# A change to a kernel

A Trainium2 kernel in raw Bass. Each change is traced through the code before it is run; then its result is given, and at the end why.

## The inputs

From the reference program:

~~~python
kernel_name = 'mk_adj_resnorm_d4_adj_r2_b6daa0'
~~~

The reference program's inputs, by name, type and shape:

~~~text
x: float32 [32, 256, 384]
adj: bool [32, 256, 256]
L0_gnn_W: float32 [12, 384, 32]
L0_gnn_b: float32 [32]
L0_gnn_w_src: float32 [12, 32, 1]
L0_gnn_w_dst: float32 [12, 32, 1]
L0_gnn_H_w: float32 [384, 384]
L0_gnn_H_b: float32 [384]
L1_gnn_Wq: float32 [384, 384]
L1_gnn_bq: float32 [384]
L1_gnn_Wk: float32 [384, 384]
L1_gnn_bk: float32 [384]
L1_gnn_Wv: float32 [384, 384]
L1_gnn_bv: float32 [384]
L1_gnn_Wf: float32 [384, 384]
L1_gnn_bf: float32 [384]
L2_gnn_Wq: float32 [384, 384]
L2_gnn_bq: float32 [384]
L2_gnn_Wk: float32 [384, 384]
L2_gnn_bk: float32 [384]
L2_gnn_Wv: float32 [384, 384]
L2_gnn_bv: float32 [384]
L2_gnn_Wf: float32 [384, 384]
L2_gnn_bf: float32 [384]
L3_gnn_Wq: float32 [384, 384]
L3_gnn_bq: float32 [384]
L3_gnn_Wk: float32 [384, 384]
L3_gnn_bk: float32 [384]
L3_gnn_Wv: float32 [384, 384]
L3_gnn_bv: float32 [384]
L3_gnn_Wf: float32 [384, 384]
L3_gnn_bf: float32 [384]
~~~

## The kernel

This version passes the check below. Parts that the changes do not touch are left out, as marked.

~~~python
import concourse.bass as bass
from concourse import mybir
from contextlib import ExitStack
F32 = mybir.dt.float32
F32R = mybir.dt.float32r
BF16 = mybir.dt.bfloat16
U8 = mybir.dt.uint8
ALU = mybir.AluOpType
ACT = mybir.ActivationFunctionType
P = 128
B, N, D = 32, 256, 384
NT = N // P
DC = D // P
HALVES = B // 2
UNROLLED = 5
EPS = 1e-5
GAT_HEADS, GAT_DIM = 12, 32
HEADS, HEAD_DIM = 6, 64
# ... lines 19 to 21 left out
BIG = 3e38
START = 4
def at(per_unit, half, u, n):
    return half * (2 * per_unit) + (u * per_unit + n + START)
def start(eng, *sems):
    for s in sems:
        eng.sem_inc(s, START)
def f32(ap):
    return ap.bitcast(F32)
def every_slot(eng, first, slot):
    last = first + (HALVES - 1)
# ... lines 33 to 41 left out
def behind(cur, prev, heads, j, lag):
    unit, h = (cur, j - lag) if j >= lag else (prev, j - lag + heads)
    return (*unit, h) if unit else None
def held(eng, sem, value, passed):
    eng.wait_ge(sem, value)
    eng.sem_inc(passed, 1)
def product(pe, out, a, b, first=True, last=True):
    pe.matmul(out, a[1], b[0], start=first, stop=False)
    pe.matmul(out, a[0], b[1], start=False, stop=False)
# ... lines 51 to 56 stand in the diff
    with ExitStack() as ctx:
        def sb(name, shape, dt=F32):
            return ctx.enter_context(nc.sbuf_tensor("g_" + name, shape, dt))
        def sem(name):
# ... lines 61 to 67 stand in the diff
        sd_hi, sd_lo = sb("sd_hi", [P, DC, P], F32R), sb("sd_lo", [P, DC, P], F32R)
        b_sb = sb("b", [P, D])
# ... lines 70 to 84 stand in the diff
        exps = sb("exps", [P, 4, NT, N])
        nmax = sb("nmax", [P, 2, GAT_HEADS, NT])
        sums = sb("sums", [P, 2, GAT_HEADS, NT])
        recs = sb("recs", [P, 2, GAT_HEADS, NT])
        pt_sb = sb("pt_copy", [P, PT_BUFS, NT, N])
        ct = [sb(f"ct{p}", [P, GROUPS, N]) for p in range(2)]
# ... lines 91 to 99 left out
        z_ps = [ctx.enter_context(nc.psum_tensor(f"g_z{i}", [P, NT, N], F32)) for i in range(2)]
        pt_ps = [ctx.enter_context(nc.psum_tensor(f"g_pt{i}", [P, NT, N], F32)) for i in range(2)]
        cx_ps = [ctx.enter_context(nc.psum_tensor(f"g_cx{i}", [P, 512], F32)) for i in range(2)]
        pj_ps = [ctx.enter_context(nc.psum_tensor(f"g_pj{i}", [P, 512], F32)) for i in range(2)]
        passed = sem("passed")
        x_loaded = [sem(f"x_loaded{p}") for p in range(2)]
        stored = [sem(f"stored{p}") for p in range(2)]
# ... lines 107 to 112 stand in the diff
        hi_copied = sem("hi_copied")
        pj_read = sem("pj_read")
        back_made, back_read = sem("back_made"), sem("back_read")
        scores, lrelu, maxed = sem("scores"), sem("lrelu"), sem("maxed")
        exped, inverted = sem("exped"), sem("inverted")
        transposed = sem("transposed")
        pt_even_read, pt_odd_read = sem("pt_even_read"), sem("pt_odd_read")
        pt_read = [pt_even_read, pt_odd_read]
        contexts, ctx_read, ctx_bias, ctx_min, ctx_exp, elu_done = (
            sem("contexts"), sem("ctx_read"), sem("ctx_bias"), sem("ctx_min"), sem("ctx_exp"), sem("elu_done"))
# ... lines 123 to 135 stand in the diff
        T_LAG, C_LAG = 2, 3
        def step(half, u, k):
            return at(STEPS, half, u, k)
        def reads(half, u, k):
            return at(len(READ_STEPS), half, u, READ_STEPS[k])
        def evictions(half, u, h):
            return at(GAT_HEADS // 2, half, u, h // 2 + 1)
        def pt_slot(u, h):
            return (GAT_HEADS * u + h) % PT_BUFS
        def pj_bank(k):
            return pj_ps[BANK[k]]
# ... lines 147 to 149 left out
        def _(sp):
# ... lines 151 to 154 left out
            def store(half, u):
                held(sp, ln_done, at(NT, half, u, NT), passed)
# ... lines 157 to 159 left out
            for tile, source in ((ident, ident_dram), (sel, sel_dram), (w_stage, w), (sd_stage, w_sd), (hb_stage, hb_rows)):
                sp.dma_start(tile[:], source).then_inc(consts_loaded, 16)
            sp.dma_start(b_sb[:, :], b_row.partition_broadcast(P)).then_inc(consts_loaded, 16)
            load(0, 1)
            load_att_weights(sp, att_w, 0, att_w_stage, att_w_loaded)
            def load_again(half, u):
                held(sp, x_used, at(1, half, u, 1), passed)
# ... lines 167 to 175 left out
            store(HALVES - 2, 1)
            store(HALVES - 1, 0)
            store(HALVES - 1, 1)
            for u in range(2):
# ... lines 180 to 192 stand in the diff
                pool.wait_ge(var_eps, at(1, half, u, 1))
                pool.tensor_tensor(rstd[:, :], var[:, :], half_neg[:, :], ALU.pow).then_inc(rstd_done, 1)
            def add_bias(half, u):
                for t in range(NT):
                    pool.wait_ge(back_read, at(NT, half, u, t + 1))
                    last = pool.tensor_tensor(cx[:, t, :], cx[:, t, :], b_sb[:, :], ALU.add)
                last.then_inc(ctx_bias, 1)
            def total(half, u):
                held(pool, gated, at(1, half, u, 1), passed)
                pool.tensor_tensor(mix[:, :, :], mix[:, :, :], residual[u][:, :, :], ALU.add).then_inc(summed, 1)
            def share_of_x(half, u):
                pool.wait_ge(summed, at(1, half, u, -1))
                held(pool, gate_done, at(NT, half, u, NT), passed)
                pool.tensor_scalar(residual[u][:, :, :], gate[u][:, :, :], -1.0, 3.0, ALU.mult, ALU.add).then_inc(x_share, 1)
                pool.wait_ge(x_share, at(1, half, u, 1))
                pool.tensor_tensor(residual[u][:, :, :], residual[u][:, :, :], x_sb[u][:, :, :], ALU.mult).then_inc(x_used, 1)
            def layer_norm(half, u):
                pool.wait_ge(stored[u], half * 16 + START)
                held(pool, rstd_done, at(1, half, u, 1), passed)
                for t in range(NT):
                    pool.tensor_scalar(out_sb[u][:, t, :], mix[:, t, :], mv[:, t, 0:1], rstd[:, t:t + 1], ALU.subtract, ALU.mult).then_inc(ln_done, 1)
            def slot(cur, nxt, prev):
                for j in range(GAT_HEADS):
                    if nxt and j == 2:
                        make_mask(*nxt, prev)
                    if cur and j == 4:
                        share_of_x(*cur)
                    if prev and j == 6:
# ... lines 221 to 230 stand in the diff
            start(act, pj_hi, lrelu, exped, pt_even_read, ctx_read, ctx_exp, gate_done)
            act.wait_ge(consts_loaded, 6 * 16)
            for m in range(2):
                act.activation(w_hi[:, m], w_stage[:, m], ACT.Identity).then_inc(w_hi_done, 1)
            act.activation(sd_hi[:, :, :], sd_stage[:, :, :], ACT.Identity).then_inc(w_hi_done, 1)
            act.activation(hb_hi[:, :], hb_stage[:, :], ACT.Identity).then_inc(w_hi_done, 1)
            act.wait_ge(w_hi_done, 4)
            act.activation(hb[0:32, :], hb_hi[0:32, :], ACT.Identity)
            act.activation(ones[:, :], hb_stage[:, 0:P], ACT.Identity, scale=0.0, bias=1.0).then_inc(hb_ready, 1)
            def hi_of_step(half, u, k, prev):
# ... lines 241 to 247 stand in the diff
                if prev:
                    act.wait_ge(contexts, at(GROUPS, *prev, GROUPS))
                act.activation(h_sb[u][:, t, :], ps[:, 0:D], ACT.Identity).then_inc(pj_hi, 1)
            def gate_tanh(half, u, k):
                t = 0 if k == G else 1
                act.wait_ge(x_used, at(1, half, u, -1))
                act.wait_ge(gated, at(1, half, u, -1))
                act.wait_ge(pj_made, step(half, u, k) + 1)
                act.activation(gate[u][:, t, :], pj_bank(k)[:, 0:D], ACT.Tanh, scale=0.5).then_inc(gate_done, 1)
            def slot(cur, nxt, prev):
                for j in range(GAT_HEADS):
                    if cur:
                        act.wait_ge(scores, at(GAT_HEADS, *cur, j + 1))
                        act.wait_ge(exped, at(GAT_HEADS, *cur, j - 2))
                        act.activation(v_sb[:, j % 3], z_ps[j % 2][:, :, :], ACT.Relu, scale=-0.8).then_inc(lrelu, 1)
                    if head := behind(cur, prev, GAT_HEADS, j, 1):
                        half, u, h = head
                        act.wait_ge(maxed, at(GAT_HEADS, half, u, h + 1))
                        act.wait_ge(transposed, at(GAT_HEADS, half, u, h - 3))
                        for t in range(NT):
                            last = act.activation(exps[:, h % 4, t, :], v_sb[:, h % 3, t, :], ACT.Exp, scale=-1.0,
                                                  bias=nmax[:, u, h, t:t + 1], accum_out=sums[:, u, h, t:t + 1])
                        last.then_inc(exped, 1)
                    if nxt and PLAN.get(j) in HI_STEPS:
                        hi_of_step(*nxt, PLAN[j], prev)
                    head = behind(cur, prev, GAT_HEADS, j, T_LAG)
                    if head and head[2] % 2 == 0:
                        half, u, h = head
                        act.wait_ge(transposed, at(GAT_HEADS, half, u, h + 1))
                        act.wait_ge(contexts, at(GROUPS, half, u, h // QUAD - 1))
                        act.activation(pt_sb[:, pt_slot(u, h)], pt_ps[0][:, :, :], ACT.Identity).then_inc(pt_even_read, 1)
                    head = behind(cur, prev, GAT_HEADS, j, C_LAG + 1)
                    if head and head[2] % QUAD == QUAD - 1:
                        half, u, h = head
# ... lines 282 to 284 left out
                        act.activation(ct[u][:, g, :], cx_ps[(GROUPS * u + g) % 2][:, 0:N], ACT.Identity).then_inc(ctx_read, 1)
                    if prev and j == 8:
                        act.wait_ge(ctx_min, at(1, *prev, 1))
                        act.activation(ce[:, :, :], ce[:, :, :], ACT.Exp).then_inc(ctx_exp, 1)
                    if nxt and PLAN.get(j) in (G, LAST):
                        gate_tanh(*nxt, PLAN[j])
            every_slot(act, 0, slot)
        @block.vector
# ... lines 293 to 301 stand in the diff
            dve.wait_ge(w_hi_done, 3)
            dve.tensor_tensor(sd_lo[:, :, :], sd_stage[:, :, :], f32(sd_hi[:, :, :]), ALU.subtract).then_inc(w_split, 1)
            dve.wait_ge(w_hi_done, 4)
            dve.tensor_tensor(hb[32:64, :], hb_stage[32:64, :], f32(hb_hi[32:64, :]), ALU.subtract).then_inc(w_split, 1)
            def lo_of_step(half, u, k):
                ps = pj_bank(k)
                if k in COPY_STEPS:
                    hi, lo, first = (xt_hi, xt_lo, X) if k < H else (tt_hi, tt_lo, TT)
                    cols = slice((k - first) * P, (k - first + 1) * P)
                    src = ps[:, 0:D].rearrange("p (c n) -> p c n", c=DC)
                    dve.wait_ge(pj_made, step(half, u, k) + 1)
                    dve.tensor_copy(hi[:, :, cols], src).then_inc(hi_copied, 1)
                    dve.wait_ge(hi_copied, at(len(COPY_STEPS), half, u, COPY_STEPS[k]))
# ... lines 315 to 323 stand in the diff
                dve.reciprocal(recs[:, u, :, :], sums[:, u, :, :]).then_inc(inverted, 1)
            def divide(half, u, t):
                dve.wait_ge(inverted, at(1, half, u, 1))
                dve.wait_ge(back_made, at(NT, half, u, t + 1))
                dve.tensor_tensor(cx[:, t, :].rearrange("p (h e) -> p h e", e=GAT_DIM),
                                  back_bank[:, 0:D].rearrange("p (h e) -> p h e", e=GAT_DIM),
                                  recs[:, u, :, t].unsqueeze(2).to_broadcast([P, GAT_HEADS, GAT_DIM]), ALU.mult).then_inc(back_read, 1)
            def elu_argument(half, u):
                dve.wait_ge(ctx_bias, at(1, half, u, 1))
                dve.tensor_scalar(ce[:, :, :], cx[:, :, :], 0.0, None, ALU.min).then_inc(ctx_min, 1)
            def elu_and_gate(half, u):
                dve.wait_ge(ctx_exp, at(1, half, u, 1))
                dve.scalar_tensor_tensor(cx[:, :, :], ce[:, :, :], -1.0, cx[:, :, :], ALU.add, ALU.max).then_inc(elu_done, 1)
                dve.wait_ge(elu_done, at(1, half, u, 1))
                dve.wait_ge(ln_done, at(NT, half, u, 0))
                dve.scalar_tensor_tensor(mix[:, :, :], gate[u][:, :, :], 1.0, cx[:, :, :], ALU.add, ALU.mult).then_inc(gated, 1)
            def statistics(half, u):
                dve.wait_ge(summed, at(1, half, u, 1))
                for t in range(NT):
                    dve.bn_stats(stats[:, t, :], mix[:, t, :]).then_inc(bn, 1)
                for t in range(NT):
                    held(dve, bn, at(NT, half, u, t + 1), passed)
                    dve.bn_aggr(mv[:, t, :], stats[:, t, :]).then_inc(aggr, 1)
            def slot(cur, nxt, prev):
                for j in range(GAT_HEADS):
                    if cur:
                        held(dve, lrelu, at(GAT_HEADS, *cur, j + 1), passed)
                        for t in range(NT):
                            last = dve.tensor_tensor_reduce(
                                out=v_sb[:, j % 3, t, :], in0=z_ps[j % 2][:, t, :], in1=v_sb[:, j % 3, t, :], scale=-1.0,
                                scalar=BIG, op0=ALU.add, op1=ALU.min, accum_out=nmax[:, cur[1], j, t:t + 1])
                        last.then_inc(maxed, 1)
                    if prev and j - 1 in BACK_PLAN:
                        divide(*prev, BACK_PLAN[j - 1])
                    if prev and j == 9:
                        elu_and_gate(*prev)
                    if nxt and PLAN.get(j) in READ_STEPS:
                        lo_of_step(*nxt, PLAN[j])
                    head = behind(cur, prev, GAT_HEADS, j, T_LAG)
                    if head and head[2] % 2 == 1:
                        half, u, h = head
                        dve.wait_ge(transposed, at(GAT_HEADS, half, u, h + 1))
# ... lines 366 to 374 left out
        @block.tensor
        def _(pe):
            start(pe, pj_made, back_made, scores, transposed, contexts)
            def make_step(half, u, k, chunks):
# ... lines 379 to 396 stand in the diff
                    for c in chunks:
                        last = pe.transpose(ps[:, c * P:(c + 1) * P], x_sb[u][:, t, c * P:(c + 1) * P], ident[:, :])
                elif k in (H, H + 1, G, LAST):
                    m = 0 if k in (H, H + 1) else 1
                    t = 0 if k in (H, G) else 1
                    rows = slice(t * P, (t + 1) * P)
                    for c in chunks:
                        last = product(pe, ps[:, 0:D], (xt_hi[:, c, rows], xt_lo[:, c, rows]), (w_hi[:, m, c, :], w_lo[:, m, c, :]),
                                       first=c == 0, last=m == 0 and c == DC - 1)
                    if m == 1 and DC - 1 in chunks:
                        last = pe.matmul(ps[:, 0:D], ones[:, :], hb[:, :], start=False, stop=True)
                elif k in (TT, TT + 1):
                    t = k - TT
                    for c in chunks:
                        last = pe.transpose(ps[:, c * P:(c + 1) * P], th[:, t, c * P:(c + 1) * P], ident[:, :])
                else:
                    for c in chunks:
                        last = product(pe, ps[:, 0:N], (sd_hi[:, c, :], sd_lo[:, c, :]), (tt_hi[:, c, :], tt_lo[:, c, :]),
# ... lines 415 to 417 left out
            def make_back(half, u, t, cur, nxt):
                if t == 0:
                    pe.wait_ge(ctx_read, at(GROUPS, half, u, GROUPS))
                    if nxt:
                        pe.wait_ge(pj_read, reads(*nxt, X + 1))
                    else:
                        pe.wait_ge(gate_done, at(NT, *(cur or (half, u)), NT))
                else:
                    pe.wait_ge(back_read, at(NT, half, u, t))
                for g in range(GROUPS):
                    last = pe.transpose(back_bank[:, g * P:(g + 1) * P], ct[u][:, g, t * P:(t + 1) * P], ident[:, :])
                last.then_inc(back_made, 1)
            def four_contexts(half, u, last_head):
# ... lines 431 to 434 left out
                for kt in range(NT):
                    for i in range(QUAD):
                        h = g * QUAD + i
                        cols = slice(h * GAT_DIM, (h + 1) * GAT_DIM)
                        last = pe.matmul(cx_ps[(GROUPS * u + g) % 2][i * GAT_DIM:(i + 1) * GAT_DIM, 0:N], h_sb[u][:, kt, cols], pt_sb[:, pt_slot(u, h), kt, :],
                                         start=kt == 0, stop=kt == NT - 1)
                last.then_inc(contexts, 1)
            def slot(cur, nxt, prev):
                for j in range(GAT_HEADS):
# ... lines 444 to 457 stand in the diff
                    if head := behind(cur, prev, GAT_HEADS, j, T_LAG):
                        half, u, h = head
                        pe.wait_ge(exped, at(GAT_HEADS, half, u, h + 1))
                        pe.wait_ge(pt_read[h % 2], evictions(half, u, h - 2))
                        for t in range(NT):
                            for kt in range(NT):
                                last = pe.transpose(pt_ps[h % 2][:, kt, t * P:(t + 1) * P], exps[:, h % 4, t, kt * P:(kt + 1) * P], ident[:, :])
                        last.then_inc(transposed, 1)
                    head = behind(cur, prev, GAT_HEADS, j, C_LAG)
                    if head and head[2] % QUAD == QUAD - 1:
                        four_contexts(*head)
                    if prev and j in BACK_PLAN:
                        make_back(*prev, BACK_PLAN[j], cur, nxt)
            pe.wait_ge(consts_loaded, 6 * 16)
            pe.wait_ge(consts_ready, 1)
# ... lines 473 to 475 left out
def attention_phase(nc, y, adj, w, b_col, b_row, ident_dram, w_stage, w_loaded):
# ... lines 477 to 479 left out
    with ExitStack() as ctx:
        def sb(name, shape, dt=F32):
            return ctx.enter_context(nc.sbuf_tensor("a_" + name, shape, dt))
        def sem(name):
            return ctx.enter_context(nc.semaphore("a_" + name))
        x_sb = [sb(f"x{p}", [P, NT, D]) for p in range(2)]
        adj_sb = [sb(f"adj{p}", [P, NT, N], U8) for p in range(2)]
        mask = [sb(f"mask{p}", [P, NT, N]) for p in range(2)]
# ... lines 488 to 490 left out
        ident = sb("ident", [P, P])
        half_neg = sb("half_neg", [P, NT])
        xt_hi, xt_lo = sb("xt_hi", [P, DC, N], F32R), sb("xt_lo", [P, DC, N], F32R)
        qk_hi = [sb(f"qk_hi{p}", [P, DC, 2, N], F32R) for p in range(2)]
        qk_lo = [sb(f"qk_lo{p}", [P, DC, 2, N], F32R) for p in range(2)]
        v_sb = [sb(f"v{p}", [P, NT, D]) for p in range(2)]
        logits = sb("logits", [P, 2, NT, N])
        probs = sb("probs", [P, 4, NT, N])
        nmax = sb("nmax", [P, 2, HEADS, NT])
        sums = sb("sums", [P, 2, HEADS, NT])
        recs = sb("recs", [P, 2, HEADS, NT])
        pt_sb = sb("pt_copy", [P, PT_BUFS, NT, N])
        ct_hi, ct_lo = sb("ct_hi", [P, DC, N], F32R), sb("ct_lo", [P, DC, N], F32R)
# ... lines 504 to 510 left out
        s_ps = [ctx.enter_context(nc.psum_tensor(f"a_s{i}", [P, NT, N], F32)) for i in range(2)]
        pt_ps = [ctx.enter_context(nc.psum_tensor(f"a_pt{i}", [P, NT, N], F32)) for i in range(2)]
        cx_ps = [ctx.enter_context(nc.psum_tensor(f"a_cx{i}", [P, 512], F32)) for i in range(2)]
        pj_ps = [ctx.enter_context(nc.psum_tensor(f"a_pj{i}", [P, 512], F32)) for i in range(2)]
        passed = sem("passed")
# ... lines 516 to 520 left out
        mask_ready, x_biased = sem("mask_ready"), sem("x_biased")
        pj_made = sem("pj_made")
        pj_hi = sem("pj_hi")
        pj_read = sem("pj_read")
        v_read = sem("v_read")
        back_made, back_read = sem("back_made"), sem("back_read")
        scores, maxed, exped = sem("scores"), sem("maxed"), sem("exped")
# ... lines 528 to 533 left out
        bn, aggr, var_eps, rstd_done, ln_done = sem("bn"), sem("aggr"), sem("var_eps"), sem("rstd_done"), sem("ln_done")
        X, C, VS = 0, 2, 5
        HI_STEPS = VS
        BACK_AT = VS + 1
        PLAN = {0: X, 2: C + 1, 3: C + 2, 4: VS}
        LATE_PLAN = {0: X + 1, 1: C, 5: VS + 1}
        BACK_PLAN, LATE_BACK_PLAN = {5: 1}, {4: 0}
        T_LAG, C_LAG = 2, 3
# ... lines 542 to 547 left out
        def evictions(half, u, h):
            return at(HEADS // 2, half, u, h // 2 + 1)
        def pt_slot(u, h):
            return (HEADS * u + h) % PT_BUFS
        def rows_of(s):
            return slice(s * HEAD_DIM, (s + 1) * HEAD_DIM)
# ... lines 554 to 561 left out
        def _(sp):
# ... lines 563 to 568 left out
            def store(half, pair, u):
                held(sp, ln_done, at(NT, half, u, NT), passed)
                sp.dma_start(samples(pair, u), out_sb[u][:, :, :]).then_inc(stored[u], 16)
            def load_again(half, u, pair):
                held(sp, x_biased, at(1, half, u, 1), passed)
# ... lines 574 to 589 left out
            sp.dma_start(ident[:, :], ident_dram).then_inc(ident_loaded, 16)
# ... lines 591 to 593 left out
            with sp.Fori(0, LAYERS - 1) as layer:
                held(sp, w_split, layer * 4 + 4, passed)
                held(sp, b_ready, layer + 1, passed)
# ... lines 597 to 603 left out
        def _(pool):
# ... lines 605 to 607 left out
            def make_mask(half, u, prev):
                if prev:
                    pool.wait_ge(maxed, at(HEADS, *prev, HEADS))
                held(pool, x_loaded[u], half * 32 + 32, passed)
                pool.tensor_scalar(mask[u][:, :, :], adj_sb[u][:, :, :], -1.0, -NEG * HEAD_DIM ** 0.5, ALU.add, ALU.mult).then_inc(mask_ready, 1)
# ... lines 613 to 618 left out
            def inverse_std(half, u, eps):
                held(pool, aggr, at(NT, half, u, NT), passed)
                pool.tensor_scalar(var[:, :], mv[:, :, 1], eps, None, ALU.add).then_inc(var_eps, 1)
                pool.wait_ge(var_eps, at(1, half, u, 1))
                pool.tensor_tensor(rstd[:, :], var[:, :], half_neg[:, :], ALU.pow).then_inc(rstd_done, 1)
            def layer_norm(half, u):
                pool.wait_ge(stored[u], half * 16 + START)
                held(pool, rstd_done, at(1, half, u, 1), passed)
                for t in range(NT):
                    pool.tensor_scalar(out_sb[u][:, t, :], mix[:, t, :], mv[:, t, 0:1], rstd[:, t:t + 1], ALU.subtract, ALU.mult).then_inc(ln_done, 1)
# ... lines 629 to 641 left out
        def _(act):
            start(act, pj_hi, v_read, exped, pt_even_read, ct_hi_done)
            def copy_v(half, u, t):
                act.wait_ge(pj_made, step(half, u, VS + t) + 1)
                act.wait_ge(contexts, at(DC, half, u, -DC))
                act.activation(v_sb[u][:, t, :], pj_bank(u, VS + t)[:, 0:D], ACT.Identity).then_inc(v_read, 1)
            def hi_of_step(half, u, k):
                ps = pj_bank(u, k)
                act.wait_ge(pj_made, step(half, u, k) + 1)
                if k < C:
                    cols = slice((k - X) * P, (k - X + 1) * P)
                    act.activation(xt_hi[:, :, cols], ps[:, 0:D].rearrange("p (c n) -> p c n", c=DC), ACT.Identity).then_inc(pj_hi, 1)
                else:
# ... lines 655 to 657 left out
                    last.then_inc(pj_hi, 1)
            def begin(layer):
                act.wait_ge(w_loaded, layer * 16 + 16)
                act.wait_ge(back_made, layer * (NT * B) + START)
                for m in range(4):
                    act.activation(w_hi[:, m], w_stage[:, m], ACT.Identity).then_inc(w_hi_done, 1)
                act.wait_ge(b_ready, layer + 1)
            def slot(cur, nxt, prev):
                for j in range(HEADS):
                    if nxt and j - 1 in LATE_PLAN:
                        hi_of_step(*nxt, LATE_PLAN[j - 1])
                    if head := behind(cur, prev, HEADS, j, 1):
                        half, u, h = head
                        i = (HEADS * u + h) % 4
                        act.wait_ge(maxed, at(HEADS, half, u, h + 1))
                        act.wait_ge(transposed, at(HEADS, half, u, h - 3))
# ... lines 674 to 681 left out
                    head = behind(cur, prev, HEADS, j, T_LAG)
                    if head and head[2] % 2 == 0:
                        half, u, h = head
                        act.wait_ge(transposed, at(HEADS, half, u, h + 1))
                        act.wait_ge(contexts, at(DC, half, u, h // 2 - 1))
                        act.activation(pt_sb[:, pt_slot(u, h)], pt_ps[0][:, :, :], ACT.Identity).then_inc(pt_even_read, 1)
                    head = behind(cur, prev, HEADS, j, C_LAG + 1)
                    if head and head[2] % 2 == 1:
# ... lines 690 to 693 left out
                        act.activation(ct_hi[:, c, :], cx_ps[(DC * u + c) % 2][:, 0:N], ACT.Identity, bias=bc[:, V, c:c + 1]).then_inc(ct_hi_done, 1)
# ... lines 695 to 698 left out
        def _(dve):
            start(dve, pj_read, back_read, maxed, inverted, normed, pt_odd_read, ct_split, bn, aggr)
            def lo_of_step(half, u, k):
                ps = pj_bank(u, k)
                dve.wait_ge(pj_hi, at(HI_STEPS, half, u, k + 1))
                if k < C:
                    cols = slice((k - X) * P, (k - X + 1) * P)
                    dve.tensor_tensor(xt_lo[:, :, cols], ps[:, 0:D].rearrange("p (c n) -> p c n", c=DC), f32(xt_hi[:, :, cols]), ALU.subtract).then_inc(pj_read, 1)
                else:
                    c = k - C
                    for m in (Q, K):
                        last = dve.scalar_tensor_tensor(qk_lo[u][:, c, m, :], ps[:, m * N:(m + 1) * N], bc[:, m, c:c + 1],
                                                        f32(qk_hi[u][:, c, m, :]), ALU.add, ALU.subtract)
                    last.then_inc(pj_read, 1)
            def normalise(half, u, h):
                dve.wait_ge(exped, at(HEADS, half, u, h + 1))
                dve.reciprocal(recs[:, u, h, :], sums[:, u, h, :]).then_inc(inverted, 1)
                dve.wait_ge(inverted, at(HEADS, half, u, h + 1))
                for t in range(NT):
                    last = dve.tensor_scalar(probs[:, (HEADS * u + h) % 4, t, :], probs[:, (HEADS * u + h) % 4, t, :], recs[:, u, h, t:t + 1], None, ALU.mult)
                last.then_inc(normed, 1)
            def begin(layer):
# ... lines 721 to 728 left out
                for m in range(4):
                    dve.wait_ge(w_hi_done, layer * 4 + m + 1)
                    dve.tensor_tensor(w_lo[:, m], w_stage[:, m], f32(w_hi[:, m]), ALU.subtract).then_inc(w_split, 1)
            def add_back(half, u, t):
                dve.wait_ge(x_biased, at(1, half, u, 1))
                dve.wait_ge(ln_done, at(NT, half, u, 0))
                dve.wait_ge(back_made, at(NT, half, u, t + 1))
                dve.tensor_tensor(mix[:, t, :], back_bank(u, t)[:, 0:D], residual[u][:, t, :], ALU.add).then_inc(back_read, 1)
            def statistics(half, u):
# ... lines 738 to 740 left out
                for t in range(NT):
                    held(dve, bn, at(NT, half, u, t + 1), passed)
                    dve.bn_aggr(mv[:, t, :], stats[:, t, :]).then_inc(aggr, 1)
            def slot(cur, nxt, prev):
                for j in range(HEADS):
                    if nxt and LATE_PLAN.get(j - 1) == X + 1:
                        lo_of_step(*nxt, X + 1)
                    if cur:
                        half, u = cur
                        if j == 0:
                            dve.wait_ge(mask_ready, at(1, half, u, 1))
                        dve.wait_ge(scores, at(HEADS, half, u, j + 1))
                        held(dve, exped, at(HEADS, half, u, j - 1), passed)
                        for t in range(NT):
                            last = dve.tensor_tensor_reduce(
                                out=logits[:, j % 2, t, :], in0=s_ps[j % 2][:, t, :], in1=mask[u][:, t, :], scale=-HEAD_DIM ** -0.5,
                                scalar=BIG, op0=ALU.add, op1=ALU.min, accum_out=nmax[:, u, j, t:t + 1])
                        last.then_inc(maxed, 1)
# ... lines 759 to 762 left out
                    if head := behind(cur, prev, HEADS, j, 1):
                        normalise(*head)
                    pair = behind(cur, prev, HEADS, j, C_LAG + 1)
                    if pair and pair[2] % 2 == 1:
# ... lines 767 to 769 left out
                        dve.scalar_tensor_tensor(ct_lo[:, c, :], cx_ps[(DC * u + c) % 2][:, 0:N], bc[:, V, c:c + 1], f32(ct_hi[:, c, :]),
                                                 ALU.add, ALU.subtract).then_inc(ct_split, 1)
# ... lines 772 to 775 left out
                    head = behind(cur, prev, HEADS, j, T_LAG)
                    if head and head[2] % 2 == 1:
                        half, u, h = head
                        dve.wait_ge(transposed, at(HEADS, half, u, h + 1))
# ... lines 780 to 785 left out
        def _(pe):
            def make_step(half, u, k, prev):
                ps = pj_bank(u, k)
                if k in (X, X + 1):
                    pe.wait_ge(v_read, at(NT, half, u, k - X - 1))
                    if k == X and prev:
                        pe.wait_ge(back_read, at(NT, *prev, 0))
                else:
                    pe.wait_ge(pj_read, at(HI_STEPS, half, u, k if k == C else k - 1))
                    if k == BACK_AT:
                        pe.wait_ge(back_read, at(NT, half, u, -3))
                if k < C:
                    t = k - X
                    pe.wait_ge(x_loaded[u], half * 32 + 32)
                    for c in range(DC):
                        last = pe.transpose(ps[:, c * P:(c + 1) * P], x_sb[u][:, t, c * P:(c + 1) * P], ident[:, :])
                elif k < VS:
                    cols = slice((k - C) * P, (k - C + 1) * P)
                    for m in (Q, K):
                        for c in range(DC):
                            last = product(pe, ps[:, m * N:(m + 1) * N], (w_hi[:, m, c, cols], w_lo[:, m, c, cols]), (xt_hi[:, c, :], xt_lo[:, c, :]),
                                           first=c == 0, last=c == DC - 1)
                else:
                    rows = slice((k - VS) * P, (k - VS + 1) * P)
                    for c in range(DC):
                        last = product(pe, ps[:, 0:D], (xt_hi[:, c, rows], xt_lo[:, c, rows]), (w_hi[:, V, c, :], w_lo[:, V, c, :]),
                                       first=c == 0, last=c == DC - 1)
                last.then_inc(pj_made, 1)
            def make_back(half, u, t, cur, nxt):
                if t == 0:
                    pe.wait_ge(ct_split, at(DC, half, u, DC))
                if nxt:
                    pe.wait_ge(pj_read, at(HI_STEPS, *nxt, HI_STEPS))
# ... lines 819 to 822 left out
                rows = slice(t * P, (t + 1) * P)
                for c in range(DC):
                    last = product(pe, back_bank(u, t)[:, 0:D], (ct_hi[:, c, rows], ct_lo[:, c, rows]), (w_hi[:, O, c, :], w_lo[:, O, c, :]),
                                   first=c == 0, last=c == DC - 1)
                last.then_inc(back_made, 1)
            def pair_of_scores(u, c):
                q, k = [[part[u][:, c, m, :] for part in (qk_hi, qk_lo)] for m in (Q, K)]
                for t in range(NT):
                    nodes = slice(t * P, (t + 1) * P)
# ... lines 832 to 834 left out
                for product_of_head in last:
                    product_of_head.then_inc(scores, 1)
            def pair_of_contexts(half, u, last_head):
                c = last_head // 2
                pe.wait_ge(pt_even_read, evictions(half, u, last_head - 1))
                pe.wait_ge(pt_odd_read, evictions(half, u, last_head))
                pe.wait_ge(v_read, at(NT, half, u, NT))
                pe.wait_ge(ct_split, at(DC, half, u, c - 1))
                for kt in range(NT):
                    for s in range(2):
                        h = 2 * c + s
                        last = pe.matmul(cx_ps[(DC * u + c) % 2][rows_of(s), 0:N], v_sb[u][:, kt, h * HEAD_DIM:(h + 1) * HEAD_DIM], pt_sb[:, pt_slot(u, h), kt, :],
                                         start=kt == 0, stop=kt == NT - 1)
                last.then_inc(contexts, 1)
# ... lines 849 to 851 left out
            def slot(cur, nxt, prev):
                for j in range(HEADS):
                    if cur and j % 2 == 0:
                        half, u = cur
                        if j == 0:
# ... lines 857 to 865 stand in the diff
                        make_back(*prev, BACK_PLAN[j], cur, nxt)
                    if head := behind(cur, prev, HEADS, j, T_LAG):
                        half, u, h = head
                        i = (HEADS * u + h) % 4
                        pe.wait_ge(normed, at(HEADS, half, u, h + 1))
                        pe.wait_ge(pt_read[h % 2], evictions(half, u, h - 2))
                        for t in range(NT):
# ... lines 873 to 878 stand in the diff
                        make_back(*prev, LATE_BACK_PLAN[j], cur, nxt)
            start(pe, pj_made, back_made, scores, transposed, contexts)
            pe.wait_ge(ident_loaded, 16)
            layers(pe, begin, slot)
def load_att_weights(sp, w, layer, w_stage, w_loaded):
    sp.dma_start(w_stage[:, :, :, :], w[bass.ds(layer, 1), :, :].rearrange("o p n -> p (o n)").rearrange("p (m c n) -> p m c n", m=4, c=DC)).then_inc(w_loaded, 16)
def build(nc, x, adj, gat_w, gat_sd, gat_b, gat_hb, att_w, att_b_col, att_b_row, ident, sel, y):
    with ExitStack() as ctx:
        w_stage = ctx.enter_context(nc.sbuf_tensor("w_stage", [P, 4, DC, D], F32))
        w_loaded = ctx.enter_context(nc.semaphore("w_loaded"))
        gat_phase(nc, x, adj, y, gat_w, gat_sd, gat_b, gat_hb, ident, sel, att_w, w_stage, w_loaded)
        attention_phase(nc, y, adj, att_w, att_b_col, att_b_row, ident, w_stage, w_loaded)
def kernel(**inputs):
    import numpy as np
    import concourse.bacc as bacc
    from concourse.bass_utils import run_bass_kernel_spmd
    a = {name: np.asarray(value) for name, value in inputs.items()}
    def rows_in(mats):
        return np.ascontiguousarray(np.stack([m.reshape(DC, P, -1) for m in mats]).transpose(2, 0, 1, 3))
    w_heads = a["L0_gnn_W"].transpose(1, 0, 2).reshape(D, D)
    w_sd = np.zeros((D, P), np.float32)
    for h in range(GAT_HEADS):
# ... lines 901 to 910 stand in the diff
        "adj": np.ascontiguousarray(a["adj"]),
        "gat_w": rows_in([w_heads, a["L0_gnn_H_w"].T]),
        "gat_sd": rows_in([w_sd])[:, 0],
        "gat_b": np.tile(a["L0_gnn_b"], GAT_HEADS),
        "gat_hb": np.concatenate([np.tile(np.concatenate([a["L0_gnn_H_b"][None], np.zeros((31, D), np.float32)]), (2, 1))]),
        "att_w": np.stack([rows_in([a[n + m] for m in ("Wq", "Wk", "Wv", "Wf")]).reshape(P, -1) for n in names]),
        "att_b_col": np.stack([rows_in([a[n + m].reshape(D, 1) for m in ("bq", "bk", "bv")]).reshape(P, -1) for n in names]),
        "att_b_row": np.stack([a[n + "bf"] for n in names]),
        "ident": np.eye(P, dtype=np.float32),
        "sel": sel,
    }
    arrays = {n: np.ascontiguousarray(v) for n, v in arrays.items()}
    nc = bacc.Bacc("TRN2", target_bir_lowering=False, num_devices=1)
    drams = [nc.dram_tensor(n, v.shape, mybir.dt.from_np(v.dtype), kind="ExternalInput").ap() for n, v in arrays.items()]
    y = nc.dram_tensor("y", (B, N, D), F32, kind="ExternalOutput").ap()
    build(nc, *drams, y)
    return run_bass_kernel_spmd(nc, [arrays], core_ids=[0]).results[0]["y"]
~~~

## The check

Each version is built for the chip and then run in the instruction-level simulator with its race detector on. The run must end, and the outputs must be finite and agree with the reference within bounds. A version can fail by a data race, a semaphore race, a deadlock, NaN or inf, wrong values, a read of memory that it has not written, or a refusal by the build. The simulator fills memory that was never written with NaN and refuses most reads of bytes that still belong to an earlier tile. The race detector takes semaphore waits and drains, with what follows from them, as order. Queue order serves between TensorE's matmuls and transposes, except in the row-tile case below; on another engine it does not order a compute instruction's write after an earlier compute instruction's read, whatever the distance. It also counts as data races, when nothing orders them, two engines on one PSUM bank and 32-partition quadrant, reads included; two matmuls from different row tiles of one tiling mode into one bank and quadrant; and two Pool instructions in which different Q7 cores both read or both write the same 16 partitions, the cores being counted from each operand's start partition. A wait on an engine's compute instruction covers its earlier compute instructions. Most reads of SBUF or PSUM bytes last written under another tensor's name are refused, padding included.

## Change 1, to the kernel above

~~~diff
--- before.py
+++ after.py
@@ -51,6 +51,7 @@
     return pe.matmul(out, a[0], b[0], start=False, stop=last)
 def gat_phase(nc, x, adj, y, w, w_sd, b_row, hb_rows, ident_dram, sel_dram, att_w, att_w_stage, att_w_loaded):
     STEPS = 9
+    HALF = P // 2
     QUAD = P // GAT_DIM
     GROUPS = GAT_HEADS // QUAD
     PT_BUFS = 2 * QUAD
@@ -61,7 +62,7 @@
             return ctx.enter_context(nc.semaphore("g_" + name))
         x_sb = [sb(f"x{p}", [P, NT, D]) for p in range(2)]
         adj_sb = [sb(f"adj{p}", [P, NT, N], U8) for p in range(2)]
-        mask = [sb(f"mask{p}", [P, NT, N], BF16) for p in range(2)]
+        mask = [sb(f"mask{p}", [P, NT, N], F32R) for p in range(2)]
         w_stage = sb("w_stage", [P, 2, DC, D])
         w_hi, w_lo = sb("w_hi", [P, 2, DC, D], F32R), sb("w_lo", [P, 2, DC, D], F32R)
         sd_stage = sb("sd_stage", [P, DC, P])
@@ -70,15 +71,15 @@
         hb_stage, hb_hi, hb = sb("hb_stage", [2 * 32, D]), sb("hb_hi", [2 * 32, D], F32R), sb("hb", [2 * 32, D], F32R)
         ones = sb("ones", [2 * 32, P], F32R)
         ident = sb("ident", [P, P])
-        ident_bf = sb("ident_bf", [P, P], BF16)
-        sel = sb("sel", [P, 2, GAT_HEADS])
-        sel_dst = sb("sel_dst", [P, GAT_HEADS, P], F32R)
-        sel_src = sb("sel_src", [P, GAT_HEADS, N], F32R)
+        ident_r = sb("ident_r", [P, P], F32R)
+        sel = sb("sel", [P, GAT_HEADS])
+        z_left = [sb(f"z_left{p}", [P, N], F32R) for p in range(2)]
+        z_right = [sb(f"z_right{p}", [P, GAT_HEADS, N], F32R) for p in range(2)]
         half_neg = sb("half_neg", [P, NT])
         xt_hi, xt_lo = sb("xt_hi", [P, DC, N], F32R), sb("xt_lo", [P, DC, N], F32R)
         th = sb("th", [P, NT, D])
         tt_hi, tt_lo = sb("tt_hi", [P, DC, N], F32R), sb("tt_lo", [P, DC, N], F32R)
-        sd = [sb(f"sd{p}", [P, N], F32R) for p in range(2)]
+        s_dst = [sb(f"s_dst{p}", [P, N], F32R) for p in range(2)]
         h_sb = [sb(f"h{p}", [P, NT, D]) for p in range(2)]
         gate = [sb(f"gate{p}", [P, NT, D]) for p in range(2)]
         v_sb = sb("v", [P, 3, NT, N])
@@ -107,6 +108,7 @@
         consts_loaded = sem("consts_loaded")
         consts_ready, half_ready = sem("consts_ready"), sem("half_ready")
         w_hi_done, w_split, hb_ready = sem("w_hi_done"), sem("w_split"), sem("hb_ready")
+        z_right_done = sem("z_right_done")
         mask_ready, x_share, x_used = sem("mask_ready"), sem("x_share"), sem("x_used")
         pj_made = sem("pj_made")
         pj_hi = sem("pj_hi")
@@ -123,13 +125,15 @@
         gate_done = sem("gate_done")
         gated, summed, bn, aggr = sem("gated"), sem("summed"), sem("bn"), sem("aggr")
         var_eps, rstd_done, ln_done = sem("var_eps"), sem("rstd_done"), sem("ln_done")
-        X, H, TT, G, SD, LAST = 0, 2, 4, 6, 7, 8
+        X, H, TT, SD, G, LAST = 0, 2, 4, 6, 7, 8
+        Z_GROUP = 3
+        DST, SRC = slice(0, HALF), slice(HALF, P)
         ALL = tuple(range(DC))
         PE_PLAN = {0: [(X, ALL)], 1: [], 2: [(X + 1, ALL)], 3: [(H, (0, 1))], 4: [(H, (2,))], 5: [(H + 1, (0, 1))], 6: [(H + 1, (2,))],
-                   7: [(TT, ALL)], 8: [(TT + 1, ALL)], 9: [(G, ALL)], 10: [(SD, ALL)], 11: [(LAST, ALL)]}
+                   7: [(TT, ALL)], 8: [(TT + 1, ALL)], 9: [(SD, ALL)], 10: [(G, ALL)], 11: [(LAST, ALL)]}
         PLAN = {j: k for j, made in PE_PLAN.items() for k, chunks in made if DC - 1 in chunks}
         BACK_PLAN = {4: 0, 5: 1}
-        BANK = {X: 0, X + 1: 1, H: 0, H + 1: 0, TT: 1, TT + 1: 0, G: 1, SD: 0, LAST: 1}
+        BANK = {X: 0, X + 1: 1, H: 0, H + 1: 0, TT: 1, TT + 1: 0, SD: 1, G: 0, LAST: 1}
         HI_STEPS = {H: 1, H + 1: 2, SD: 3}
         READ_STEPS = {X: 1, X + 1: 2, TT: 3, TT + 1: 4, SD: 5}
         COPY_STEPS = {X: 1, X + 1: 2, TT: 3, TT + 1: 4}
@@ -180,13 +184,22 @@
                 sp.wait_ge(stored[u], 16 * HALVES + START)
         @block.gpsimd
         def _(pool):
-            start(pool, mask_ready, x_share, x_used, ctx_bias, summed, rstd_done, var_eps, ln_done)
+            start(pool, z_right_done, mask_ready, x_share, x_used, ctx_bias, summed, rstd_done, var_eps, ln_done)
             pool.memset(half_neg[:, :], -0.5).then_inc(half_ready, 1)
             def make_mask(half, u, prev):
                 if prev:
                     pool.wait_ge(scores, at(GAT_HEADS, *prev, GAT_HEADS))
                 held(pool, x_loaded[u], half * 32 + 32, passed)
                 pool.tensor_scalar(mask[u][:, :, :], adj_sb[u][:, :, :], -1.0, -MASKED_GAT, ALU.add, ALU.mult).then_inc(mask_ready, 1)
+            def spread_targets(half, u, prev):
+                if prev:
+                    pool.wait_ge(scores, at(GAT_HEADS, *prev, GAT_HEADS))
+                held(pool, pj_read, reads(half, u, SD), passed)
+                for h in range(0, GAT_HEADS, Z_GROUP):
+                    heads = slice(h, h + Z_GROUP)
+                    shape = [P, Z_GROUP, N]
+                    pool.tensor_tensor(z_right[u][:, heads, :], f32(s_dst[u][:, :]).unsqueeze(1).to_broadcast(shape),
+                                       sel[:, heads].unsqueeze(2).to_broadcast(shape), ALU.mult).then_inc(z_right_done, 1)
             def inverse_std(half, u, eps):
                 held(pool, aggr, at(NT, half, u, NT), passed)
                 pool.tensor_scalar(var[:, :], mv[:, :, 1], eps, None, ALU.add).then_inc(var_eps, 1)
@@ -221,10 +234,14 @@
                         add_bias(*prev)
                     if prev and j == 9:
                         total(*prev)
+                    if nxt and j == 10:
+                        spread_targets(*nxt, prev)
                     if prev and j == 11:
                         inverse_std(*prev, 4 * EPS)
                         layer_norm(*prev)
             pool.wait_ge(half_ready, 1)
+            pool.wait_ge(consts_loaded, 6 * 16)
+            pool.wait_ge(consts_ready, 1)
             every_slot(pool, 0, slot)
         @block.scalar
         def _(act):
@@ -241,7 +258,8 @@
                 ps = pj_bank(k)
                 act.wait_ge(pj_made, step(half, u, k) + 1)
                 if k == SD:
-                    act.activation(sd[u][:, :], ps[:, 0:N], ACT.Identity).then_inc(pj_hi, 1)
+                    act.activation(z_left[u][SRC, :], ps[SRC, 0:N], ACT.Identity)
+                    act.activation(s_dst[u][DST, :], ps[DST, 0:N], ACT.Identity).then_inc(pj_hi, 1)
                     return
                 t = k - H
                 act.activation(th[:, t, :], ps[:, 0:D], ACT.Tanh)
@@ -293,9 +311,11 @@
         def _(dve):
             start(dve, pj_read, hi_copied, back_read, maxed, inverted, pt_odd_read, ctx_min, elu_done, gated, bn, aggr)
             dve.wait_ge(consts_loaded, 6 * 16)
-            dve.tensor_copy(ident_bf[:, :], ident[:, :])
-            dve.tensor_copy(sel_dst[:, :, :], sel[:, 0, :].unsqueeze(2).to_broadcast([P, GAT_HEADS, P]))
-            dve.tensor_copy(sel_src[:, :, :], sel[:, 1, :].unsqueeze(2).to_broadcast([P, GAT_HEADS, N])).then_inc(consts_ready, 1)
+            dve.tensor_copy(ident_r[:, :], ident[:, :])
+            for p in range(2):
+                for part, rows in ((z_left, DST), (s_dst, SRC)):
+                    last = dve.tensor_scalar(part[p][rows, :], ident[rows, 0:1].to_broadcast([HALF, N]), 0.0, 1.0, ALU.mult, ALU.add)
+            last.then_inc(consts_ready, 1)
             for m in range(2):
                 dve.wait_ge(w_hi_done, m + 1)
                 dve.tensor_tensor(w_lo[:, m], w_stage[:, m], f32(w_hi[:, m]), ALU.subtract).then_inc(w_split, 1)
@@ -315,9 +335,9 @@
                     dve.tensor_tensor(lo[:, :, cols], src, f32(hi[:, :, cols]), ALU.subtract).then_inc(pj_read, 1)
                     return
                 dve.wait_ge(pj_hi, at(len(HI_STEPS), half, u, HI_STEPS[SD]))
-                for q in (1, 3):
+                for part, q in ((z_left, 3), (s_dst, 1)):
                     rows = slice(32 * q, 32 * q + 32)
-                    last = dve.tensor_tensor(sd[u][rows, :], ps[rows, 0:N], f32(sd[u][rows, :]), ALU.subtract)
+                    last = dve.tensor_tensor(part[u][rows, :], ps[rows, 0:N], f32(part[u][rows, :]), ALU.subtract)
                 last.then_inc(pj_read, 1)
             def invert(half, u):
                 dve.wait_ge(exped, at(GAT_HEADS, half, u, GAT_HEADS))
@@ -379,18 +399,18 @@
                 ps = pj_bank(k)
                 if chunks[0] == 0:
                     if k == X:
-                        pe.wait_ge(pj_read, reads(half, u, SD) - len(READ_STEPS))
+                        pe.wait_ge(gate_done, at(NT, half, u, 1 - NT))
                     elif k == TT:
                         pe.wait_ge(back_read, at(NT, half, u, -NT))
                         pe.wait_ge(pj_hi, at(len(HI_STEPS), half, u, HI_STEPS[H + 1]))
-                    elif k in (X + 1, LAST):
-                        pe.wait_ge(gate_done, at(NT, half, u, 0 if k == X + 1 else 1))
+                    elif k == X + 1:
+                        pe.wait_ge(gate_done, at(NT, half, u, 0))
                     elif k in (H + 1, TT + 1):
                         pe.wait_ge(pj_hi, at(len(HI_STEPS), half, u, HI_STEPS[{H + 1: H, TT + 1: H + 1}[k]]))
                         if k == H + 1:
                             pe.wait_ge(pj_read, reads(half, u, X + 1))
                     else:
-                        pe.wait_ge(pj_read, reads(half, u, {H: X, G: TT, SD: TT + 1}[k]))
+                        pe.wait_ge(pj_read, reads(half, u, {H: X, SD: TT + 1, G: TT + 1, LAST: SD}[k]))
                 if k in (X, X + 1):
                     t = k - X
                     pe.wait_ge(x_loaded[u], half * 32 + 32)
@@ -444,14 +464,13 @@
                     if cur:
                         half, u = cur
                         if j == 0:
-                            pe.wait_ge(pj_read, reads(half, u, SD))
                             pe.wait_ge(mask_ready, at(1, half, u, 1))
+                        if j % Z_GROUP == 0:
+                            pe.wait_ge(z_right_done, at(GAT_HEADS // Z_GROUP, half, u, j // Z_GROUP + 1))
                         pe.wait_ge(maxed, at(GAT_HEADS, half, u, j - 1))
+                        pe.matmul(z_ps[j % 2][:, :, :], ident_r[:, :], mask[u][:, :, :], start=True, stop=False)
                         for t in range(NT):
-                            z = z_ps[j % 2][:, t, :]
-                            pe.matmul(z, sel_dst[:, j, :], sd[u][:, :], start=True, stop=False)
-                            pe.matmul(z, sd[u][:, t * P:(t + 1) * P], sel_src[:, j, :], start=False, stop=False)
-                            last = pe.matmul(z, ident_bf[:, :], mask[u][:, t, :], start=False, stop=True)
+                            last = pe.matmul(z_ps[j % 2][:, t, :], z_left[u][:, t * P:(t + 1) * P], z_right[u][:, j, :], start=False, stop=t == NT - 1)
                         last.then_inc(scores, 1)
                     for k, chunks in PE_PLAN[j] if nxt else ():
                         make_step(*nxt, k, chunks)
@@ -857,9 +876,6 @@
                             pe.wait_ge(pj_read, at(HI_STEPS, half, u, HI_STEPS))
                         pe.wait_ge(maxed, at(HEADS, half, u, j))
                         pair_of_scores(u, j // 2)
-                    head = behind(cur, prev, HEADS, j, C_LAG)
-                    if head and head[2] % 2 == 1:
-                        pair_of_contexts(*head)
                     if nxt and j in PLAN:
                         make_step(*nxt, PLAN[j], prev)
                     if prev and j in BACK_PLAN:
@@ -873,6 +889,9 @@
                             for kt in range(NT):
                                 last = pe.transpose(pt_ps[h % 2][:, kt, t * P:(t + 1) * P], probs[:, i, t, kt * P:(kt + 1) * P], ident[:, :])
                         last.then_inc(transposed, 1)
+                    head = behind(cur, prev, HEADS, j, C_LAG)
+                    if head and head[2] % 2 == 1:
+                        pair_of_contexts(*head)
                     if nxt and j in LATE_PLAN:
                         make_step(*nxt, LATE_PLAN[j], prev)
                     if prev and j in LATE_BACK_PLAN:
@@ -901,10 +920,10 @@
         rows = slice(h * GAT_DIM, (h + 1) * GAT_DIM)
         for q, name in enumerate(("L0_gnn_w_dst", "L0_gnn_w_dst", "L0_gnn_w_src", "L0_gnn_w_src")):
             w_sd[rows, 32 * q + h] = a[name][h, :, 0]
-    sel = np.zeros((P, 2, GAT_HEADS), np.float32)
+    sel = np.zeros((P, GAT_HEADS), np.float32)
     for h in range(GAT_HEADS):
         for q in range(4):
-            sel[32 * q + h, q // 2, h] = 1.0
+            sel[32 * q + h, h] = 1.0
     names = [f"L{layer}_gnn_" for layer in range(1, LAYERS + 1)]
     arrays = {
         "x": np.ascontiguousarray(a["x"]),
~~~

### Trace

1. The hunks in order.
- `HALF = 64`.
- `mask` goes from BF16 to F32R.
- `ident_bf`, `sel_dst`, `sel_src` and `sd` become `ident_r`, `z_left`, `z_right` and `s_dst`; `sel` loses an axis.
- New semaphore `z_right_done`.
- SD moves to j=9, G to j=10; SD takes bank 1, G bank 0.
- Pool gains `spread_targets` at j=10 and two start waits.
- ACT splits the SD copy; DVE changes its constants and lo rows.
- PE changes the waits in `make_step` and the z matmuls.
- In attention, `pair_of_contexts` moves behind the transposes.
- The host `sel` changes shape.

2. Space per partition. Growth is 2048 (mask) + 256 (ident_r) + 2048 (z_left) + 24576 (z_right), and 48 + 6144 + 12288 go, so about 10.2 KiB net. The printed g_ tensors come to about 145000 bytes. The unseen lines hold cx, ce, mix, residual and out_sb, about 21.5 KB if shaped like their uses. The outer `w_stage` adds 18432. That is near 185000 against about 208 KiB usable, so it is not close.

3. Does the new product give the same z? Row 32q+h of SD holds dst for q=0,1 and src for q=2,3. `z_left` has 1.0 in rows 0..63, src hi in 64..95, src lo in 96..127. `s_dst` has dst hi in 0..31, dst lo in 32..63, 1.0 in 64..127. `z_right[:, h, :]` is `s_dst` times `sel[k,h]`, nonzero only at k = h, 32+h, 64+h, 96+h. The sum at (i, n) is dst hi + dst lo at n plus src hi + src lo at i. The old pair of matmuls gave the same. Host `sel[32 * q + h, h]` matches, and the DMA tile `[P, 12]` matches its source.

4. Are all rows written? DVE writes `z_left[p][0:64]` and `s_dst[p][64:128]` with `0.0, 1.0, MULT, ADD`, both p, before `consts_ready`. ACT writes the other halves from `ps`, whose 128 rows all come from the 128-column `sd_hi`. DVE lo covers q=3 in `z_left` and q=1 in `s_dst`, with PSUM input, SBUF input and output in one quadrant. Lanes 12..31 of each quadrant are finite zeros or ones times `sel` zero, so no NaN enters.

5. PSUM group. `pe.matmul(z_ps[j % 2][:, :, :], ident_r, mask[u])` writes 2*256 = 512 fp32, exactly one bank, with `start=True`. Its `first_mm` clears the bank's bits and sets those of all 512 columns. The t=0 and t=1 matmuls use `start=False` on columns 0..255 and 256..511, so both accumulate. Does `stop=False` on t=0 spoil the read? The Trainium skill's PSUM page says `last_mm` has no observable effect on hardware. Both operands are F32R, 512 moving columns is the stated maximum, and `ident_r` is exact. Adding z to the mask rather than the mask to z changes nothing where the mask is zero. MASKED_GAT is unseen, but F32R is no coarser than the bf16 it replaces.

6. Bank order within a unit, bank 0: X, H, H+1, TT+1, G; bank 1: X+1, back, TT, SD, LAST.
- SD waits `pj_read` of TT+1, which covers the DVE read of TT in bank 1 and all of tt_hi and tt_lo.
- G waits for TT+1, the last reader of bank 0.
- LAST waits `pj_read` of SD; DVE's last lo follows `pj_hi`, so ACT's read is covered as well.
- The next X waits `at(2, half, u, -1)`. For unit (0,1) that is 2-1+4 = 5, the first gate tanh, which is G's. For (0,0) it is 3, under START 4.
- X+1 waits 6 for (0,1), which is LAST's tanh.
- TT keeps its wait on the previous unit's `back_read`.
Each reuse has a reader's wait.

7. `z_right_done`. Pool starts it at 4 and adds 4 per unit (h = 0, 3, 6, 9). PE waits `at(4, half, u, j//3+1)`: unit (0,0) waits 5, 6, 7, 8; unit (0,1) waits 9..12; unit (15,1) ends at 120+4+4+4 = 132. Only Pool increments it, in order. The counts agree.

8. The removed `pe.wait_ge(pj_read, reads(half, u, SD))`: who orders `z_left` lo before PE reads it? DVE increments `pj_read`, Pool is held on it, Pool's product increments `z_right_done`, and PE waits. LAST on PE waits for the same SD read in the previous slot, so there are two paths.

9. Overwrites two units later. ACT writes `z_left[u]` and `s_dst[u]` after `pj_made` of SD, which PE issued after all scores of the older same-u unit. Matmuls complete in program order. Pool's older read of `s_dst[u]` precedes `z_right_done`, which PE waited on before those scores. Pool's write of `z_right[u]` waits on all 12 `scores` of prev. ACT's first split copy carries no increment, but the wait on its second covers it.

10. Pool operands. `tensor_tensor` reads SBUF `s_dst` and `sel` and writes SBUF, all from partition 0, so each core stays on its own 16 partitions. Nothing here touches PSUM. `sel` is covered by `consts_loaded` at 96: five loop DMAs plus `b_sb`. The four products write disjoint heads.

11. Can slot order lock? At j=9 PE needs DVE's j=8 read of TT+1, which needs TT+1, issued at j=8. ACT at j=9 needs SD, issued before PE's later work. DVE at j=9 runs `elu_and_gate(prev)`, fed by ACT at j=8, then the SD lo. Pool's `total(prev)` at j=9 needs `gated`; `spread_targets` at j=10 needs the SD lo. PE first needs `z_right_done` at j=0 of the next slot. ACT's tanh of G at j=10 needs `gated` of prev, given by DVE at j=9. The place of `statistics` is left out, but `total` is issued before the new hold, so `summed` is not blocked. No cycle is seen.

12. Attention move. Contexts for heads 2c, 2c+1 run at global j = 2c+4. The transpose now ahead handles head 2c+2 and waits for eviction of head 2c, whose copy waits for pair c-1 at most, made at 2c+2. DVE and ACT consume contexts at lag 4, one step later. At j=4 VS now precedes pair 0 of cur; `copy_v` waits on the prev unit's contexts, completed at j=2. The late `make_back` at j=4 needs pair 2 of prev, also from j=2. The `pt_sb`, `v_sb` and `cx_ps` reuses shown keep explicit `contexts` or `ct_split` waits, so none rests on the old PE order. The ct_hi waits are left out of the page.

13. Weighing. No certain fault appears in arithmetic, counts, banks or slot order. The riskiest new access is PE reading `z_left` lo without its old direct wait; `held(pool, pj_read, reads(half, u, SD), passed)` followed by the PE wait on `z_right_done` closes it. Some doubt stays with the group whose stop flag falls on only half the bank, and with the hidden slot lines. The forecast is a pass.

Verdict before the run: it passes the check (chance of passing: 84 in 100).

### Result

The version passed the check. It also gave the right result on a Trainium2 chip.

## Why change 1 passed

A near version failed with a data race:

~~~text
RaceCondition: Serialization hazard (Pool instruction with Q7 core 4 reading SBUF partitions 64-79 then Pool instruction with Q7 core 0 reading SBUF partitions 64-79): the earlier instruction is Pool instruction #7 and engine Pool is only synchronized with Pool instructions through #5 when the current instruction issues; two Q7 cores both reading, or both writing, the same 16 SBUF partitions at the same time can corrupt data and hang the Pool engine (seen on trn2 hardware). Make the Pool engine wait for the earlier instruction's completion before it issues the current one.
Earlier instruction:
[cut]
~~~

From that version to this one (the hunks that bear on the fault; 12 others are left out):

~~~diff
--- before.py
+++ after.py
@@ -193,5 +192,5 @@
                 held(pool, x_loaded[u], half * 32 + 32, passed)
                 pool.tensor_scalar(mask[u][:, :, :], adj_sb[u][:, :, :], -1.0, -MASKED_GAT, ALU.add, ALU.mult).then_inc(mask_ready, 1)
-            def spread_sources(half, u, prev):
+            def spread_targets(half, u, prev):
                 if prev:
                     pool.wait_ge(scores, at(GAT_HEADS, *prev, GAT_HEADS))
@@ -199,7 +198,7 @@
                 for h in range(0, GAT_HEADS, Z_GROUP):
                     heads = slice(h, h + Z_GROUP)
-                    shape = [HALF, Z_GROUP, N]
-                    pool.tensor_tensor(z_right[u][SRC, heads, :], f32(s_src[u][SRC, :]).unsqueeze(1).to_broadcast(shape),
-                                       sel[SRC, 1, heads].unsqueeze(2).to_broadcast(shape), ALU.mult).then_inc(z_right_done, 1)
+                    shape = [P, Z_GROUP, N]
+                    pool.tensor_tensor(z_right[u][:, heads, :], f32(s_dst[u][:, :]).unsqueeze(1).to_broadcast(shape),
+                                       sel[:, heads].unsqueeze(2).to_broadcast(shape), ALU.mult).then_inc(z_right_done, 1)
             def inverse_std(half, u, eps):
                 held(pool, aggr, at(NT, half, u, NT), passed)
@@ -243,4 +242,5 @@
             pool.wait_ge(half_ready, 1)
             pool.wait_ge(consts_loaded, 6 * 16)
+            pool.wait_ge(consts_ready, 1)
             every_slot(pool, 0, slot)
         @block.scalar
@@ -312,8 +312,8 @@
             start(dve, pj_read, hi_copied, back_read, maxed, inverted, pt_odd_read, ctx_min, elu_done, gated, bn, aggr)
             dve.wait_ge(consts_loaded, 6 * 16)
-            dve.tensor_copy(ident_bf[:, :], ident[:, :])
+            dve.tensor_copy(ident_r[:, :], ident[:, :])
             for p in range(2):
-                dve.tensor_scalar(z_left[p][SRC, :], ident[SRC, 0:1].to_broadcast([HALF, N]), 0.0, 1.0, ALU.mult, ALU.add)
-                last = dve.tensor_copy(z_right[p][DST, :, :], sel[DST, 0, :].unsqueeze(2).to_broadcast([HALF, GAT_HEADS, N]))
+                for part, rows in ((z_left, DST), (s_dst, SRC)):
+                    last = dve.tensor_scalar(part[p][rows, :], ident[rows, 0:1].to_broadcast([HALF, N]), 0.0, 1.0, ALU.mult, ALU.add)
             last.then_inc(consts_ready, 1)
             for m in range(2):
~~~

The rule comes from the message: two Pool instructions in which different Q7 cores read the same 16 partitions need a completion wait between them. The check adds that the cores are counted from each operand's start partition.

The near version's product read `s_src[u][SRC, :]` and `sel[SRC, 1, heads]`, which start at partition 64, so core 0 read partitions 64-79. Pool's full-height instructions start at 0, where core 4 reads 64-79. The message matches that pair: core 4, then core 0. Its instruction text is cut; the earlier one is likely the `make_mask` `tensor_scalar` over `adj_sb[u]`. The waits on `scores` and `pj_read` did not cover instruction #7.

This version puts the constant ones into `s_dst` rows `SRC` and uses `shape = [P, Z_GROUP, N]`, `s_dst[u][:, :]` and `sel[:, heads]`. Every printed Pool operand now starts at partition 0, so each core keeps its own partitions. `pool.wait_ge(consts_ready, 1)` orders Pool after DVE's write of those ones.

The new PSUM group also holds: the mask matmul fills one bank of 512 fp32 with `start=True`, and the two z matmuls add with `start=False`. By the PSUM skill page, stop has no observable effect on hardware.

The trace in hindsight. Step 10 decided it: "all from partition 0, so each core stays on its own 16 partitions" is what the near version lacked, although step 13 ranked another access as the riskiest. Recounted and right: 10448 bytes of net growth (10.2 KiB), 145016 bytes for the printed tensors, `z_right_done` waits of 5 to 8 and a final 132, and gate waits of 3 and 5. The result settles the doubt about the stop flag on half a bank, and the slot order. Step 2 estimated unseen tensors; steps 5, 11 and 12 left MASKED_GAT, the place of `statistics` and the ct_hi waits to omitted lines.

To carry over. When a Pool instruction is added or narrowed to a partition range, compare its operands' start partitions with those of Pool instructions it is not synchronized with: where the ranges overlap, starts in different 16-partition blocks put different Q7 cores on the same 16 partitions, and both reading or both writing them is the hazard.
